# Final output projection moved to a separate PSUM bank, and the hi/lo split of the output-bias matrix moved later on the vector engine

A Trainium2 kernel in raw Bass, reviewed for correctness before it was run.

## The reference

~~~python
import numpy as np
import jax
import jax.numpy as jnp
def _softmax(x, axis=-1):
    return jax.nn.softmax(x, axis=axis)
def _gelu(x):
    return jax.nn.gelu(x, approximate=True)
def _silu(x):
    return jax.nn.silu(x)
def _sigmoid(x):
    return jax.nn.sigmoid(x)
def _layernorm(x, axis=-1, eps=1e-05):
    m = jnp.mean(x, axis=axis, keepdims=True)
    v = jnp.var(x, axis=axis, keepdims=True)
    return (x - m) / jnp.sqrt(v + eps)
def _scatter_add(tgt, idx, src, axis=0):
    return tgt.at[idx].add(src)
def _segment_sum(src, seg, n):
    return jax.ops.segment_sum(src, seg, n)
kernel_name = 'mk_prb_d1_jaxref_r8_3fcf5b'
def setup_inputs(seed: int=0):
    np.random.seed(seed)
    _w = jnp.asarray
    def _L0_attn_setup():
        import math
        import jax, jax.numpy as jnp
        import numpy as np
        NUM_HEADS = 32
        NUM_KV_HEADS = 8
        HEAD_DIM = 128
        HIDDEN = 512
        ROPE_THETA = 500000.0
        ROPE_FACTOR = 8.0
        HIGH_FF = 4.0
        LOW_FF = 1.0
        ORIG_MAX_POS = 1024
        def _llama3_inv_freq():
            inv = 1.0 / ROPE_THETA ** (np.arange(0, HEAD_DIM, 2, dtype=np.float32) / HEAD_DIM)
            wavelen = 2.0 * np.pi / inv
            low_wl = ORIG_MAX_POS / LOW_FF
            high_wl = ORIG_MAX_POS / HIGH_FF
            inv_scaled = np.where(wavelen > low_wl, inv / ROPE_FACTOR, inv)
            smooth = (ORIG_MAX_POS / wavelen - LOW_FF) / (HIGH_FF - LOW_FF)
            smoothed = (1.0 - smooth) / ROPE_FACTOR * inv + smooth * inv
            is_medium = (wavelen <= low_wl) & (wavelen >= high_wl)
            return jnp.asarray(np.where(is_medium, smoothed, inv_scaled), dtype=jnp.float32)
        def _rotate_half(x):
            h = x.shape[-1] // 2
            return jnp.concatenate([-x[..., h:], x[..., :h]], axis=-1)
        key = jax.random.key(seed)
        ks = jax.random.split(key, 5)
        s = 0.02
        return {'x': jax.random.normal(ks[0], (1, 256, HIDDEN), dtype=jnp.float32), 'Wq': jax.random.normal(ks[1], (NUM_HEADS * HEAD_DIM, HIDDEN), dtype=jnp.float32) * s, 'Wk': jax.random.normal(ks[2], (NUM_KV_HEADS * HEAD_DIM, HIDDEN), dtype=jnp.float32) * s, 'Wv': jax.random.normal(ks[3], (NUM_KV_HEADS * HEAD_DIM, HIDDEN), dtype=jnp.float32) * s, 'Wo': jax.random.normal(ks[4], (HIDDEN, NUM_HEADS * HEAD_DIM), dtype=jnp.float32) * s}
    _L0_attn_in = _L0_attn_setup()
    def _L0_ffn_setup():
        import jax, jax.numpy as jnp
        import numpy as np
        DIM = 512
        INTER = 128
        E = 16
        GROUPS = 4
        LIM = 2
        K = 2
        SHARED_INTER = 2 * INTER
        SCALE = 1.0
        key = jax.random.key(seed)
        ks = jax.random.split(key, 16)
        def n(k, shape, s=0.02):
            return jax.random.normal(k, shape, jnp.float32) * s
        return {'x': jax.random.normal(ks[0], (1, 256, DIM), jnp.float32), 'router_w': n(ks[1], (DIM, E)), 'router_b': n(ks[2], (E,)), 'router_bias': n(ks[3], (E,), 1.0), 'ew1': n(ks[4], (E, DIM, INTER)), 'eb1': n(ks[5], (E, INTER)), 'ew2': n(ks[6], (E, DIM, INTER)), 'eb2': n(ks[7], (E, INTER)), 'ew3': n(ks[8], (E, INTER, DIM)), 'eb3': n(ks[9], (E, DIM)), 'sw1': n(ks[10], (DIM, SHARED_INTER)), 'sb1': n(ks[11], (SHARED_INTER,)), 'sw2': n(ks[12], (DIM, SHARED_INTER)), 'sb2': n(ks[13], (SHARED_INTER,)), 'sw3': n(ks[14], (SHARED_INTER, DIM)), 'sb3': n(ks[15], (DIM,))}
    _L0_ffn_in = _L0_ffn_setup()
    _d = {'L0_attn_x': _L0_attn_in['x'], 'L0_attn_Wq': _L0_attn_in['Wq'], 'L0_attn_Wk': _L0_attn_in['Wk'], 'L0_attn_Wv': _L0_attn_in['Wv'], 'L0_attn_Wo': _L0_attn_in['Wo'], 'L0_ffn_router_w': _L0_ffn_in['router_w'], 'L0_ffn_router_b': _L0_ffn_in['router_b'], 'L0_ffn_router_bias': _L0_ffn_in['router_bias'], 'L0_ffn_ew1': _L0_ffn_in['ew1'], 'L0_ffn_eb1': _L0_ffn_in['eb1'], 'L0_ffn_ew2': _L0_ffn_in['ew2'], 'L0_ffn_eb2': _L0_ffn_in['eb2'], 'L0_ffn_ew3': _L0_ffn_in['ew3'], 'L0_ffn_eb3': _L0_ffn_in['eb3'], 'L0_ffn_sw1': _L0_ffn_in['sw1'], 'L0_ffn_sb1': _L0_ffn_in['sb1'], 'L0_ffn_sw2': _L0_ffn_in['sw2'], 'L0_ffn_sb2': _L0_ffn_in['sb2'], 'L0_ffn_sw3': _L0_ffn_in['sw3'], 'L0_ffn_sb3': _L0_ffn_in['sb3']}
    _x0 = _d['L0_attn_x']
    _d['L0_attn_x'] = jax.random.normal(jax.random.fold_in(jax.random.key(seed), 1), (2, 512, 512), dtype=_x0.dtype)
    del _x0
    return _d
def reference(L0_attn_x, L0_attn_Wq, L0_attn_Wk, L0_attn_Wv, L0_attn_Wo, L0_ffn_router_w, L0_ffn_router_b, L0_ffn_router_bias, L0_ffn_ew1, L0_ffn_eb1, L0_ffn_ew2, L0_ffn_eb2, L0_ffn_ew3, L0_ffn_eb3, L0_ffn_sw1, L0_ffn_sb1, L0_ffn_sw2, L0_ffn_sb2, L0_ffn_sw3, L0_ffn_sb3):
    def _L0_attn_ref(x, Wq, Wk, Wv, Wo):
        import math
        import jax, jax.numpy as jnp
        import numpy as np
        NUM_HEADS = 32
        NUM_KV_HEADS = 8
        HEAD_DIM = 128
        HIDDEN = 512
        ROPE_THETA = 500000.0
        ROPE_FACTOR = 8.0
        HIGH_FF = 4.0
        LOW_FF = 1.0
        ORIG_MAX_POS = 1024
        def _llama3_inv_freq():
            inv = 1.0 / ROPE_THETA ** (np.arange(0, HEAD_DIM, 2, dtype=np.float32) / HEAD_DIM)
            wavelen = 2.0 * np.pi / inv
            low_wl = ORIG_MAX_POS / LOW_FF
            high_wl = ORIG_MAX_POS / HIGH_FF
            inv_scaled = np.where(wavelen > low_wl, inv / ROPE_FACTOR, inv)
            smooth = (ORIG_MAX_POS / wavelen - LOW_FF) / (HIGH_FF - LOW_FF)
            smoothed = (1.0 - smooth) / ROPE_FACTOR * inv + smooth * inv
            is_medium = (wavelen <= low_wl) & (wavelen >= high_wl)
            return jnp.asarray(np.where(is_medium, smoothed, inv_scaled), dtype=jnp.float32)
        def _rotate_half(x):
            h = x.shape[-1] // 2
            return jnp.concatenate([-x[..., h:], x[..., :h]], axis=-1)
        B, T, _ = x.shape
        G = NUM_HEADS // NUM_KV_HEADS
        q = jnp.einsum('bth,oh->bto', x, Wq).reshape(B, T, NUM_HEADS, HEAD_DIM).transpose(0, 2, 1, 3)
        k = jnp.einsum('bth,oh->bto', x, Wk).reshape(B, T, NUM_KV_HEADS, HEAD_DIM).transpose(0, 2, 1, 3)
        v = jnp.einsum('bth,oh->bto', x, Wv).reshape(B, T, NUM_KV_HEADS, HEAD_DIM).transpose(0, 2, 1, 3)
        inv_freq = _llama3_inv_freq()
        pos = jnp.arange(T, dtype=jnp.float32)
        freqs = pos[:, None] * inv_freq[None, :]
        emb = jnp.concatenate([freqs, freqs], axis=-1)
        cos, sin = (jnp.cos(emb), jnp.sin(emb))
        q = q * cos + _rotate_half(q) * sin
        k = k * cos + _rotate_half(k) * sin
        qg = q.reshape(B, NUM_KV_HEADS, G, T, HEAD_DIM)
        scale = 1.0 / math.sqrt(HEAD_DIM)
        scores = jnp.einsum('bkgtd,bksd->bkgts', qg, k) * scale
        causal = jnp.tril(jnp.ones((T, T), dtype=bool))
        scores = jnp.where(causal, scores, -jnp.inf)
        attn = jax.nn.softmax(scores, axis=-1)
        out = jnp.einsum('bkgts,bksd->bkgtd', attn, v)
        out = out.reshape(B, NUM_HEADS, T, HEAD_DIM).transpose(0, 2, 1, 3).reshape(B, T, NUM_HEADS * HEAD_DIM)
        return jnp.einsum('bto,ho->bth', out, Wo)
    def _L0_ffn_ref(x, router_w, router_b, router_bias, ew1, eb1, ew2, eb2, ew3, eb3, sw1, sb1, sw2, sb2, sw3, sb3):
        import jax, jax.numpy as jnp
        import numpy as np
        DIM = 512
        INTER = 128
        E = 16
        GROUPS = 4
        LIM = 2
        K = 2
        SHARED_INTER = 2 * INTER
        SCALE = 1.0
        shape = x.shape
        xt = x.reshape(-1, DIM)
        T = xt.shape[0]
        logits = xt @ router_w + router_b
        scores = jax.nn.softmax(logits.astype(jnp.float32), axis=-1) + router_bias
        g = scores.reshape(T, GROUPS, E // GROUPS)
        _, gidx = jax.lax.top_k(g.max(axis=-1), LIM)
        keep = jnp.zeros((T, GROUPS), bool).at[jnp.arange(T)[:, None], gidx].set(True)
        masked = jnp.where(keep[:, :, None], g, -jnp.inf).reshape(T, E)
        _, idx = jax.lax.top_k(masked, K)
        vals = (jnp.take_along_axis(scores, idx, axis=1) * SCALE).astype(x.dtype)
        gate = jnp.zeros((T, E), x.dtype).at[jnp.arange(T)[:, None], idx].add(vals)
        def step(y, p):
            w1, b1, w2, b2, w3, b3, ge = p
            h = jax.nn.silu(xt @ w1 + b1) * (xt @ w2 + b2)
            return (y + ge[:, None] * (h @ w3 + b3), None)
        y, _ = jax.lax.scan(step, jnp.zeros_like(xt), (ew1, eb1, ew2, eb2, ew3, eb3, gate.T))
        z = jax.nn.silu(xt @ sw1 + sb1) * (xt @ sw2 + sb2) @ sw3 + sb3
        return (y + z).reshape(shape)
    x = L0_attn_x
    xn = _layernorm(x, axis=-1)
    x = x + _L0_attn_ref(xn, L0_attn_Wq, L0_attn_Wk, L0_attn_Wv, L0_attn_Wo) + _L0_ffn_ref(xn, L0_ffn_router_w, L0_ffn_router_b, L0_ffn_router_bias, L0_ffn_ew1, L0_ffn_eb1, L0_ffn_ew2, L0_ffn_eb2, L0_ffn_ew3, L0_ffn_eb3, L0_ffn_sw1, L0_ffn_sb1, L0_ffn_sw2, L0_ffn_sb2, L0_ffn_sw3, L0_ffn_sb3)
    return x
_drawn_inputs = setup_inputs
def setup_inputs(seed=0):
    import zlib
    import numpy as np
    out = dict(_drawn_inputs(seed))
    spreads = {}
    factors = {'L0_attn_Wq': 4.271,
     'L0_attn_Wk': 4.181,
     'L0_ffn_router_w': 8.0,
     'L0_ffn_router_b': 184.084,
     'L0_ffn_eb1': 8.0,
     'L0_ffn_eb2': 8.0,
     'L0_ffn_sb1': 36.075,
     'L0_ffn_sb2': 34.934,
     'L0_ffn_sb3': 2.862}
    for name, (base, spread) in spreads.items():
        noise = np.random.default_rng([zlib.crc32(name.encode()), seed]).standard_normal(out[name].shape)
        drawn = base * np.exp(spread * noise) if base else spread * noise
        out[name] = jnp.asarray(drawn.astype(out[name].dtype))
    for name, factor in factors.items():
        out[name] = (out[name] * factor).astype(out[name].dtype)
    return out
~~~

## The kernel before

This version passed the check below.

Parts that the change does not touch are left out, as marked.

~~~python
from contextlib import ExitStack
import numpy as np
import concourse.bass as bass
from concourse import mybir
F32 = mybir.dt.float32
F32R = mybir.dt.float32r
BF16 = mybir.dt.bfloat16
ALU = mybir.AluOpType
ACT = mybir.ActivationFunctionType
AX_X = mybir.AxisListType.X
P = 128
B, T, D = 2, 512, 512
TB = T // P
NB = B * TB
HC = D // P
HEADS, KV = 32, 8
G = HEADS // KV
E, GROUPS, TOPG, TOPK = 16, 4, 2, 2
EG = E // GROUPS
SLOTS = E + 2
PAIRS = SLOTS // 2
EPS = 1e-5
BIG = 3.0e38
MASKED = -1.0e38
TR_BANKS, ROUTE_BANK, GATE_BANKS = (5, 6, 0, 1), 7, (1, 3)
LT_BANKS = (3, 4)
UP_BANKS, LIN_BANKS, DOWN_BANKS = (0, 1), (2, 3), (4, 5, 6, 7)
B3_BANKS = UP_BANKS + LIN_BANKS
S_BANKS, PROJ_BANK, OUT_BANK, PT_BANKS, OT_BANK = (0, 1, 2), 3, 4, (5, 6), 7
FIRST_Q_BANKS, FIRST_KV_BANKS, FIRST_KT_BANK = (0, 1, 4, 5), (2, 3), 6
SHARE = [((0, 1), (2, 3)), ((0, 1), (2, 3)), ((0,), (1,), (2,), (3,)), ((0,), (1,), (2,), (3,))]
HALVES = [((0,), (1,)), ((0,), (1,)), ((0, 1), (2, 3)), ((0, 1), (2, 3))]
USES = 12
USE0 = [0, 2, 4, 8]
TRS = 10
TR0 = [0, 1, 3, 6]
Q_SLOT, Q_ORDER = (4, 0, 1, 3), (1, 2, 5, 6)
K_SLOT, K_ORDER, V_SLOT, V_ORDER = 2, 3, 4, 4
def wait_count(eng, sem, value):
    if not isinstance(value, int) or value > 0:
        eng.wait_ge(sem, value)
def count(per_step, g, b, k):
    return (2 * per_step) * g + (per_step * b + k)
def block_before(g, b, i, n=1):
    i -= n
    return (g, b, i) if i >= 0 else (g, 0, i + TB) if b else (g - 1, 1, i + TB)
def build(nc, x, wq, wk, wv, wo, experts, eb3, router_w, router_b, router_bias,
          q_cos, q_sin, k_rot, out):
    gate_rows = nc.dram_tensor("gate_rows", (E, B * T), F32).ap()
    xt = x.rearrange("(n p) d -> n p d", p=P)
    ot = out.rearrange("(n p) d -> n p d", p=P)
    with ExitStack() as ctx:
        def sb(name, shape, dt=F32, stack=ctx):
            return stack.enter_context(nc.sbuf_tensor(name, shape, dt))
        def sem(name):
            return ctx.enter_context(nc.semaphore(name))
# ... lines 57 to 65 left out
        bank = [ctx.enter_context(nc.psum_tensor(f"bank{i}", [P, 512], F32)) for i in range(8)]
# ... lines 67 to 93 left out
        gT_lo = sb("gT_lo", [P, B * T], F32R, early)
        b3 = sb("b3", [P, D], stack=early)
        b3_hi = sb("b3_hi", [P, D], F32R, early)
        b3_lo = sb("b3_lo", [P, D], F32R, early)
        eraw = sb("eraw", [P, 2, 3 * D + 2], stack=early)
        ew_hi = sb("ew_hi", [P, 2, 3, D], F32R, early)
# ... lines 100 to 148 left out
        pT_psum, pT_hi_ok, pT_split, pv_done = (sem(n) for n in ("pT_psum", "pT_hi_ok", "pT_split", "pv_done"))
        oT_hi_ok, oT_split, o_psum, o_added = (sem(n) for n in ("oT_hi_ok", "oT_split", "o_psum", "o_added"))
        stored = sem("stored")
        pool_free = sem("pool_free")
        block = ctx.enter_context(nc.Block())
        EXPERTS_DONE = NB * PAIRS
        @block.sync
        def _(sp):
# ... lines 157 to 163 left out
            sp.wait_ge(b3_zero, 1)
            sp.dma_start(b3[0:E + 1, :], eb3).then_inc(small_in, 16)
            for s in range(2):
                sp.dma_start(eraw[:, s, :], experts[s]).then_inc(eraw_in[s], 16)
# ... lines 168 to 193 left out
            def key_head(g, more):
# ... lines 195 to 199 left out
                if more:
# ... lines 201 to 210 left out
                    load(V_SLOT, row(wv, g + 1))
            with sp.Fori(0, KV - 1) as g:
                key_head(g, True)
            key_head(KV - 1, False)
            for n in range(NB):
                sp.wait_ge(o_added, 8 * (KV - 1) + n + 1)
                sp.dma_start(ot[n], y[:, n, :]).then_inc(stored, 16)
            sp.wait_ge(stored, 16 * NB)
        @block.gpsimd
        def _(pool):
# ... lines 221 to 233 left out
            def split(hi, lo, src, hi_ok, lo_ok, n):
                nc.gpsimd.tensor_scalar(hi, src, 1.0, 1.0, ALU.mult, ALU.mult).then_inc(hi_ok, 1)
                pool.wait_ge(hi_ok, n)
                nc.gpsimd.tensor_tensor(lo, src, hi.bitcast(F32), ALU.subtract).then_inc(lo_ok, 1)
            def expert_weights(q):
                for s in range(2):
# ... lines 240 to 256 left out
            def add_q(g, b, h):
                pool.wait_ge(q_turned, count(4, g, b, h + 1))
                wait_count(pool, q_split, count(4, g, b, h))
                nc.gpsimd.tensor_tensor(rot[:, 2, :], rot[:, 0, :], rot[:, 1, :], ALU.add).then_inc(q_summed, 1)
            def add_k(g, b, i):
                pool.wait_ge(k_turned, count(2, g, b, i + 1))
                nc.gpsimd.tensor_tensor(ksum[:, 2 * i:2 * i + 2, :], krot[:, 0], krot[:, 1], ALU.add)\
                    .then_inc(k_summed, 1)
            def split_q(g, h, used):
# ... lines 266 to 291 left out
            def step(g, b, more):
                ng, nb = (g, 1) if b == 0 else (g + 1, 0)
                feeds = more or b == 0
                for i in range(TB):
# ... lines 296 to 302 left out
                    if more:
# ... lines 304 to 311 left out
                        if (b, i) == (1, 0):
                            split_q(g + 1, 3, count(4, g, 1, 4))
            with pool.Fori(0, KV - 1) as g:
                step(g, 0, True)
                step(g, 1, True)
            step(KV - 1, 0, False)
            step(KV - 1, 1, False)
        @block.scalar
        def _(act):
# ... lines 321 to 351 left out
            def hi_q(g, b, h):
                act.wait_ge(q_summed, count(4, g, b, h + 1))
                nc.scalar.activation(q_hi[:, b, h, :], rot[:, 2, :], ACT.Copy).then_inc(q_hi_ok, 1)
            def hi_v(g, b, i, at=PROJ_BANK):
                act.wait_ge(k_turned, count(2, g, b, i + 1))
                if i == 0:
                    wait_count(act, pv_done, count(TRS, g, b, TR0[TB - 1] + 2 - 2 * TRS))
                src = bank[at].rearrange("p (n k o) -> p n k o", n=2, k=2)[:, :, 1, :]
                nc.scalar.activation(v_hi[:, b, 2 * i:2 * i + 2, :], src, ACT.Copy).then_inc(v_hi_ok, 1)
            def hi_kT(g, b, at=PROJ_BANK):
                act.wait_ge(kT_psum, count(1, g, b, 1))
                nc.scalar.activation(kT_hi[:, b, :], bank[at][:, :], ACT.Copy).then_inc(kT_hi_ok, 1)
            def exps(g, b, i, m):
                use = USE0[i] + m
# ... lines 366 to 371 left out
                last.then_inc(exps_ok, 1)
            def hi_oT(pg, pb, pi):
                act.wait_ge(pv_done, count(TRS, pg, pb, TR0[pi] + pi + 1))
                wait_count(act, o_psum, count(4 * G, pg, pb, G * (pi - 1)))
                nc.scalar.activation(oT_hi[:, pi % 2], bank[OT_BANK].rearrange("p (h t) -> p h t", h=G), ACT.Copy)\
                    .then_inc(oT_hi_ok, 1)
            def hi_pT(g, b, n):
# ... lines 379 to 393 left out
            def slot(g, b, i, more, begun):
                following = (g, 1) if b == 0 else (g + 1, 0)
                feeds = more or b == 0
                last = block_before(g, b, i)
                values = [last[:2] + (TR0[last[2]] + j,) for j in range(last[2] + 1)] if begun else []
                if i == 0 and not begun:
                    exps(g, b, 0, 0)
# ... lines 401 to 443 left out
            key_head(0, True, first=True)
            with act.Fori(1, KV - 1) as g:
                key_head(g, True)
            key_head(KV - 1, False)
            for j in range(TB):
                hi_pT(KV - 1, 1, TR0[TB - 1] + j)
            hi_oT(KV - 1, 1, TB - 1)
        @block.vector
        def _(dve):
            done = [0]
            def link(ins):
                done[0] += 1
                ins.then_inc(chain, 1)
                dve.wait_ge(chain, done[0])
            nc.vector.memset(b3[:, :], 0.0).then_inc(b3_zero, 1)
            link(nc.vector.memset(gates[:, :, :], 0.0))
            link(nc.vector.memset(gates[:, :, E:SLOTS], 1.0))
            for n in range(NB):
                dve.wait_ge(x_in[n], 16)
                last = nc.vector.bn_stats(stats[:, n, :], y[:, n, :])
            link(last)
            for n in range(NB):
                last = nc.vector.bn_aggr(mv[:, n, :], stats[:, n, :])
            link(last)
            var, std, inv, tmp = (lnt[:, k, :] for k in range(4))
            nc.vector.tensor_scalar(var, mv[:, :, 1], EPS, None, ALU.add).then_inc(var_ready, 1)
            dve.wait_ge(std_ready, 1)
            link(nc.vector.reciprocal(inv, std))
            link(nc.vector.tensor_tensor(tmp, inv, inv, ALU.mult))
            link(nc.vector.tensor_tensor(tmp, tmp, var, ALU.mult))
            link(nc.vector.tensor_scalar(tmp, tmp, -0.5, 1.5, ALU.mult, ALU.add))
            link(nc.vector.tensor_tensor(inv, inv, tmp, ALU.mult))
            for n in range(NB):
                nc.vector.tensor_scalar(xn[:, n, :], y[:, n, :], mv[:, n, 0:1], inv[:, n:n + 1],
                                        ALU.subtract, ALU.mult).then_inc(xn_ready, 1)
            dve.wait_ge(small_in, 64)
            link(nc.vector.tensor_copy(rw_hi[:, :, :], rw[:, :, :]))
            nc.vector.tensor_tensor(rw_lo[:, :, :], rw[:, :, :], rw_hi[:, :, :].bitcast(F32), ALU.subtract)\
                .then_inc(rw_ok, 1)
            link(nc.vector.tensor_copy(b3_hi[:, :], b3[:, :]))
            link(nc.vector.tensor_tensor(b3_lo[:, :], b3[:, :], b3_hi[:, :].bitcast(F32), ALU.subtract))
            for n in range(B * HC):
                c, b = n % HC, n // HC
                span = slice(b * T, (b + 1) * T)
                dve.wait_ge(xT_hi_ok, n + 1)
                nc.vector.tensor_tensor(xT_lo[:, c, span], bank[TR_BANKS[n % 4]][:, :], xT_hi[:, c, span].bitcast(F32),
                                        ALU.subtract).then_inc(xT_ok, 1)
            def hidden(q, t):
                s, b = t % 2, t // 2
                h = hid[:, t % 2, :]
                dve.wait_ge(up_psum, 4 * q + (t + 1))
                if b == 0:
                    if isinstance(q, int):
                        dve.wait_ge(ones_ok, 1)
                    else:
                        dve.wait_ge(gate_in[s], 16 * q)
                nc.vector.scalar_tensor_tensor(h, bank[LIN_BANKS[t % 2]][:, :], ebias[:, s, 1:2],
                                               gate[:, s, b * T:(b + 1) * T], ALU.add, ALU.mult).then_inc(lin_ok, 1)
                dve.wait_ge(lin_ok, 4 * q + (t + 1))
                dve.wait_ge(silu_ok, 4 * q + (t + 1))
                nc.vector.tensor_tensor(h, h, act_out[:, t % 2, :], ALU.mult).then_inc(h_ok, 1)
                dve.wait_ge(h_hi_ok, 4 * q + (t + 1))
                nc.vector.tensor_tensor(h_lo[:, s, b, :], h, h_hi[:, s, b, :].bitcast(F32), ALU.subtract)\
                    .then_inc(h_split, 1)
            def over_blocks(row):
# ... lines 509 to 512 left out
            logits = bank[ROUTE_BANK][:, 0:NB * E].rearrange("p (n e) -> p n e", n=NB)
            link(nc.vector.tensor_tensor(score, logits, over_blocks(rb[:, 0, :]), ALU.add))
            link(nc.vector.tensor_reduce(red[:, 0, :], score, AX_X, ALU.max))
            nc.vector.tensor_tensor(score, score, over_experts(red[:, 0, :]), ALU.subtract).then_inc(shifted_ok, 1)
            dve.wait_ge(exp_ok, 1)
            link(nc.vector.tensor_reduce(red[:, 1, :], score, AX_X, ALU.add))
            link(nc.vector.reciprocal(red[:, 2, :], red[:, 1, :]))
            link(nc.vector.tensor_tensor(score, score, over_experts(red[:, 2, :]), ALU.mult))
            link(nc.vector.tensor_tensor(score, score, over_blocks(rb[:, 1, :]), ALU.add))
            def top(result, v, n, k, between=lambda t: None):
                v_i = v.unsqueeze(3).broadcast_to([P, NB, n, n])
                v_j = v.unsqueeze(2).broadcast_to([P, NB, n, n])
                more, same = beat[:, 0, :, 0:n, 0:n], beat[:, 1, :, 0:n, 0:n]
                link(nc.vector.tensor_tensor(more, v_j, v_i, ALU.is_gt))
                link(nc.vector.tensor_tensor(same, v_j, v_i, ALU.is_equal))
                between(1)
                link(nc.vector.tensor_tensor(same, same, before[:, 0:n, 0:n].unsqueeze(1).broadcast_to([P, NB, n, n]),
                                             ALU.mult))
                link(nc.vector.tensor_tensor(more, more, same, ALU.add))
                between(2)
                link(nc.vector.tensor_reduce(result, more, AX_X, ALU.add))
                link(nc.vector.tensor_scalar(result, result, float(k), None, ALU.is_lt))
            dve.wait_ge(consts, 8)
            in_groups = score.rearrange("p n (g e) -> p n g e", g=GROUPS)
            link(nc.vector.tensor_reduce(grp[:, 0], in_groups, AX_X, ALU.max))
            top(grp[:, 1], grp[:, 0], GROUPS, TOPG)
            link(nc.vector.tensor_scalar(grp[:, 2], grp[:, 1], -1.0, BIG, ALU.add, ALU.mult))
            masked_groups = masked.rearrange("p n (g e) -> p n g e", g=GROUPS)
            link(nc.vector.tensor_tensor(masked_groups, in_groups,
                                         grp[:, 1].unsqueeze(3).broadcast_to([P, NB, GROUPS, EG]), ALU.mult))
            link(nc.vector.tensor_tensor(masked_groups, masked_groups,
                                         grp[:, 2].unsqueeze(3).broadcast_to([P, NB, GROUPS, EG]), ALU.add))
            hidden(0, 0)
            top(chosen, masked, E, TOPK, between=lambda t: hidden(0, t))
            nc.vector.tensor_tensor(gates[:, :, 0:E], score, chosen, ALU.mult).then_inc(gates_ok, 1)
            def add_down(q, b):
                for k in range(TB):
                    n = TB * b + k
                    dve.wait_ge(down_psum, 8 * q + (n + 1))
                    nc.vector.tensor_tensor(y[:, n, :], y[:, n, :], bank[DOWN_BANKS[n % 4]][:, :], ALU.add)\
                        .then_inc(down_added, 1)
            hidden(0, 3)
            dve.wait_ge(gT_copied, 1)
            link(nc.vector.tensor_copy(gT_hi[:, :], gT[:, :]))
            nc.vector.tensor_tensor(gT_lo[:, :], gT[:, :], gT_hi[:, :].bitcast(F32), ALU.subtract).then_inc(gT_ok, 1)
            add_down(0, 0)
            with dve.Fori(1, PAIRS) as q:
                hidden(q, 0)
                hidden(q, 1)
                add_down(q - 1, 1)
                hidden(q, 2)
                hidden(q, 3)
                add_down(q, 0)
            dve.wait_ge(down_added, EXPERTS_DONE - TB)
            for n in range(NB):
                dve.wait_ge(b3_psum, n + 1)
                nc.vector.tensor_tensor(y[:, n, :], y[:, n, :], bank[B3_BANKS[n % 4]][:, :], ALU.add)\
                    .then_inc(b3_added, 1)
            dve.wait_ge(b3_added, NB)
            add_down(PAIRS - 1, 1)
            dve.wait_ge(tables_in, 48)
            def turn_q1(g, b, h, at=PROJ_BANK):
                dve.wait_ge(q_psum, count(4, g, b, h + 1))
                wait_count(dve, q_summed, count(4, g, b, h))
                nc.vector.tensor_tensor(rot[:, 0, :], bank[at][:, :], qc[:, :], ALU.mult)
            def turn_q2(g, b, h, at=PROJ_BANK):
                q = bank[at]
                nc.vector.tensor_tensor(rot[0:64, 1, :], q[64:128, :], qs[64:128, :], ALU.mult)
                nc.vector.tensor_tensor(rot[64:128, 1, :], q[0:64, :], qs[0:64, :], ALU.mult).then_inc(q_turned, 1)
            def lo_q(g, b, h):
                dve.wait_ge(q_hi_ok, count(4, g, b, h + 1))
                nc.vector.tensor_tensor(q_lo[:, b, h, :], rot[:, 2, :], q_hi[:, b, h, :].bitcast(F32), ALU.subtract)\
                    .then_inc(q_split, 1)
            def turn_k(g, b, i, at=PROJ_BANK):
                k = bank[at].rearrange("p (n k f o) -> p n k f o", n=2, k=2, f=2)[:, :, 0]
                table = kr[:, 2 * i:2 * i + 2]
                one, two = (krot[:, m].rearrange("p n (f o) -> p n f o", f=2) for m in range(2))
# ... lines 590 to 593 left out
                nc.vector.tensor_tensor(two[:, :, 1, :], k[:, :, 0, :], table[:, :, 2, :], ALU.mult)\
                    .then_inc(k_turned, 1)
            def lo_v(g, b, i, at=PROJ_BANK):
                src = bank[at].rearrange("p (n k o) -> p n k o", n=2, k=2)[:, :, 1, :]
                dve.wait_ge(v_hi_ok, count(2, g, b, i + 1))
                nc.vector.tensor_tensor(v_lo[:, b, 2 * i:2 * i + 2, :], src, v_hi[:, b, 2 * i:2 * i + 2, :].bitcast(F32),
                                        ALU.subtract).then_inc(v_split, 1)
            def lo_kT(g, b, at=PROJ_BANK):
                dve.wait_ge(kT_hi_ok, count(1, g, b, 1))
                nc.vector.tensor_tensor(kT_lo[:, b, :], bank[at][:, :], kT_hi[:, b, :].bitcast(F32),
                                        ALU.subtract).then_inc(kT_split, 1)
            def maxima(g, b, i, m):
                heads = SHARE[i][m]
                use, k = USE0[i] + m, len(heads)
                s = bank[S_BANKS[use % 3]][:, :].rearrange("p (k s) -> p k s", k=k)[:, :, 0:P * (i + 1)]
                dve.wait_ge(s_psum, count(USES, g, b, use + 1))
                col = G * i + heads[0]
                nc.vector.tensor_reduce(nmax[:, col:col + k], s, AX_X, ALU.max, negate=True).then_inc(max_ok, 1)
            def inverse_sums(g, b, i):
                dve.wait_ge(exps_ok, count(USES, g, b, USE0[i] + len(SHARE[i])))
                nc.vector.reciprocal(rsum[:, G * i:G * i + G], psum_row[:, G * i:G * i + G]).then_inc(rsum_ok, 1)
            def lo_oT(pg, pb, pi):
                dve.wait_ge(oT_hi_ok, count(4, pg, pb, pi + 1))
                nc.vector.tensor_tensor(oT_lo[:, pi % 2], bank[OT_BANK].rearrange("p (h t) -> p h t", h=G),
                                        oT_hi[:, pi % 2].bitcast(F32), ALU.subtract).then_inc(oT_split, 1)
            def add_out(pg, pb, pi):
                dve.wait_ge(o_psum, count(4 * G, pg, pb, G * (pi + 1)))
                n = TB * pb + pi
                nc.vector.tensor_tensor(y[:, n, :], y[:, n, :], bank[OUT_BANK][:, :], ALU.add).then_inc(o_added, 1)
            def lo_pT(g, b, n):
                dve.wait_ge(pT_hi_ok, count(TRS, g, b, n + 1))
                nc.vector.tensor_tensor(pT_lo[:, n % 2, :], bank[PT_BANKS[n % 2]][:, :],
                                        pT_hi[:, n % 2, :].bitcast(F32), ALU.subtract).then_inc(pT_split, 1)
            turn_k(0, 0, 0, FIRST_KV_BANKS[0])
            lo_v(0, 0, 0, FIRST_KV_BANKS[0])
            turn_k(0, 0, 1, FIRST_KV_BANKS[1])
            lo_v(0, 0, 1, FIRST_KV_BANKS[1])
            for h in range(G):
                turn_q1(0, 0, h, FIRST_Q_BANKS[h])
                turn_q2(0, 0, h, FIRST_Q_BANKS[h])
                if h > 0:
                    lo_q(0, 0, h - 1)
                if h == 2:
                    lo_kT(0, 0, FIRST_KT_BANK)
                dve.wait_ge(q_turned, h + 1)
                wait_count(dve, q_split, h)
                nc.vector.tensor_tensor(rot[:, 2, :], rot[:, 0, :], rot[:, 1, :], ALU.add).then_inc(q_summed, 1)
            lo_q(0, 0, TB - 1)
            def lo_wo(g, c):
                dve.wait_ge(wo_hi_ok, 4 * g + (c + 1))
                nc.vector.tensor_tensor(wo_lo[:, c, :], raw[:, c, :], wo_hi[:, c, :].bitcast(F32),
                                        ALU.subtract).then_inc(wo_split, 1)
            def slot(g, b, i, more, begun, begun2):
                following = (g, 1) if b == 0 else (g + 1, 0)
                feeds = more or b == 0
                last = block_before(g, b, i)
                values = [last[:2] + (TR0[last[2]] + j,) for j in range(last[2] + 1)] if begun else []
                if feeds and i == 1:
                    turn_q1(*following, 0)
# ... lines 653 to 702 left out
                if feeds and i == 3:
                    turn_q1(*following, 3)
                    turn_q2(*following, 3)
                if begun:
                    lo_oT(*last)
                if b == 0 and i == 1:
                    lo_wo(g, 2)
                    lo_wo(g, 3)
                if begun2:
                    add_out(*block_before(g, b, i, 2))
            def key_head(g, more, first=False):
                for n in range(B * TB):
                    slot(g, n // TB, n % TB, more, n > 0 or not first, n > 1 or not first)
            key_head(0, True, first=True)
            with dve.Fori(1, KV - 1) as g:
                key_head(g, True)
            key_head(KV - 1, False)
            for j in range(TB):
                lo_pT(KV - 1, 1, TR0[TB - 1] + j)
            add_out(KV - 1, 1, TB - 2)
            lo_oT(KV - 1, 1, TB - 1)
            add_out(KV - 1, 1, TB - 1)
        @block.tensor
        def _(pe):
            def product(dst, terms, stop=True):
                for k, (a_hi, a_lo, c_hi, c_lo) in enumerate(terms):
                    nc.tensor.matmul(dst, a_lo, c_hi, start=k == 0, stop=False)
                    nc.tensor.matmul(dst, a_hi, c_lo, start=False, stop=False)
                    last = nc.tensor.matmul(dst, a_hi, c_hi, start=False, stop=stop and k == len(terms) - 1)
                return last
            pe.wait_ge(consts, 8)
            for n in range(B * HC):
                c, b = n % HC, n // HC
                pe.wait_ge(xn_ready, TB * (b + 1))
                wait_count(pe, xT_ok, n - 3)
                for k in range(TB):
                    last = nc.tensor.transpose(bank[TR_BANKS[n % 4]][:, k * P:(k + 1) * P],
                                               xn[:, TB * b + k, c * P:(c + 1) * P], ident[:, :])
                last.then_inc(xT_psum, 1)
            pe.wait_ge(rw_ok, 1)
            pe.wait_ge(xT_ok, B * HC)
            for b in range(B):
                span = slice(b * T, (b + 1) * T)
# ... lines 746 to 763 left out
            def output_biases():
# ... lines 765 to 767 left out
                for n in range(NB):
                    cols = slice(n * P, (n + 1) * P)
                    wait_count(pe, b3_added, n - 3)
                    product(bank[B3_BANKS[n % 4]][:, :],
                            [(gT_hi[:, cols], gT_lo[:, cols], b3_hi[:, :], b3_lo[:, :])]).then_inc(b3_psum, 1)
            def up(q, t):
                s, b = t % 2, t // 2
# ... lines 775 to 812 left out
            down(PAIRS - 1, 1)
            def project_q(g, b, h, c, weights, at=None):
                span = slice(b * T, (b + 1) * T)
                if c == 0 and weights:
                    pe.wait_ge(w_split, 6 * g + Q_ORDER[h])
                if c == 0 and at is None:
                    if h < 2:
                        pe.wait_ge(v_split, count(2, g, b, h + 1))
                    elif h == 2:
                        pe.wait_ge(kT_split, count(1, g, b, 1))
                    else:
                        pe.wait_ge(q_turned, count(4, g, b, 3))
                q, col = bank[PROJ_BANK if at is None else at][:, :], slice(c * P, (c + 1) * P)
                nc.tensor.matmul(q, wq_lo[:, h, col], xT_hi[:, c, span], start=c == 0, stop=False)
                nc.tensor.matmul(q, wq_hi[:, h, col], xT_lo[:, c, span], start=False, stop=False)
                last = nc.tensor.matmul(q, wq_hi[:, h, col], xT_hi[:, c, span], start=False, stop=c == HC - 1)
                if c == HC - 1:
                    last.then_inc(q_psum, 1)
            def project_kv(g, b, i, k, weights, at=None):
                if weights and k == 0:
                    pe.wait_ge(w_split, 6 * g + V_ORDER)
                if at is None and k == 0:
                    pe.wait_ge(q_turned, count(4, g, b, i))
                n = TB * b + 2 * i + k
                cols = slice(n * P, (n + 1) * P)
                last = product(bank[PROJ_BANK if at is None else at][:, k * 2 * P:(k + 1) * 2 * P],
                               [(xT_hi[:, c, cols], xT_lo[:, c, cols],
                                 wkv_hi[:, c].rearrange("p k o -> p (k o)"),
                                 wkv_lo[:, c].rearrange("p k o -> p (k o)")) for c in range(HC)])
                if k == 1:
                    last.then_inc(kv_psum, 1)
            def transpose_k(g, b, at=None):
                if at is None:
                    pe.wait_ge(q_turned, count(4, g, b, 2))
                pe.wait_ge(k_summed, count(2, g, b, 2))
                for k in range(TB):
                    last = nc.tensor.transpose(bank[PROJ_BANK if at is None else at][:, k * P:(k + 1) * P], ksum[:, k, :], ident[:, :])
                last.then_inc(kT_psum, 1)
            def scores(g, b, i, half):
# ... lines 852 to 865 left out
                        last = nc.tensor.matmul(s[:, diagonal:diagonal + P], ident16[:, :], causal[:, :],
                                                start=False, stop=True)
                    last.then_inc(s_psum, 1)
            def transpose_p(g, b, i, j):
                n = TR0[i] + j
                if j == 0:
                    pe.wait_ge(prob_ok, count(4, g, b, i + 1))
                wait_count(pe, pT_split, count(TRS, g, b, n - 1))
                for h in range(G):
                    last = nc.tensor.transpose(bank[PT_BANKS[n % 2]][:, h * P:(h + 1) * P],
                                               prob[:, i % 2, h, j * P:(j + 1) * P], ident[:, :])
                last.then_inc(pT_psum, 1)
            def values(g, b, i, j):
                n = TR0[i] + j
                pe.wait_ge(pT_split, count(TRS, g, b, n + 1))
                if j == 0:
                    wait_count(pe, oT_split, count(4, g, b, i))
                a_hi, a_lo, c_hi, c_lo = v_hi[:, b, j, :], v_lo[:, b, j, :], pT_hi[:, n % 2, :], pT_lo[:, n % 2, :]
                nc.tensor.matmul(bank[OT_BANK][:, :], a_lo, c_hi, start=j == 0, stop=False)
                nc.tensor.matmul(bank[OT_BANK][:, :], a_hi, c_lo, start=False, stop=False)
                nc.tensor.matmul(bank[OT_BANK][:, :], a_hi, c_hi, start=False, stop=j == i).then_inc(pv_done, 1)
            def project_out(pg, pb, pi, h, wo_of=None):
                if wo_of is not None:
                    pe.wait_ge(wo_split, 4 * wo_of + (h + 1))
                if h == 0:
                    pe.wait_ge(oT_split, count(4, pg, pb, pi + 1))
                    wait_count(pe, o_added, count(4, pg, pb, pi))
                dst, k = bank[OUT_BANK][:, :], pi % 2
                nc.tensor.matmul(dst, oT_lo[:, k, h], wo_hi[:, h, :], start=h == 0, stop=False)
                nc.tensor.matmul(dst, oT_hi[:, k, h], wo_lo[:, h, :], start=False, stop=False)
                last = nc.tensor.matmul(dst, oT_hi[:, k, h], wo_hi[:, h, :], start=False, stop=h == G - 1)
                last.then_inc(o_psum, 1)
            pe.wait_ge(b3_added, NB)
            project_kv(0, 0, 0, 0, True, FIRST_KV_BANKS[0])
            project_kv(0, 0, 0, 1, True, FIRST_KV_BANKS[0])
            for h in range(G):
                if h == 0:
                    project_kv(0, 0, 1, 0, True, FIRST_KV_BANKS[1])
                    project_kv(0, 0, 1, 1, True, FIRST_KV_BANKS[1])
                if h == 2:
                    pe.wait_ge(down_added, EXPERTS_DONE)
                    transpose_k(0, 0, FIRST_KT_BANK)
                for c in range(HC):
                    project_q(0, 0, h, c, True, FIRST_Q_BANKS[h])
            def slot(g, b, i, more, begun, begun2):
                ng, nb = (g, 1) if b == 0 else (g + 1, 0)
                last, last2 = block_before(g, b, i), block_before(g, b, i, 2)
                steps_q, steps_kv, steps_out = [], [], []
                if more or b == 0:
                    steps_q = [lambda c=c: project_q(ng, nb, i, c, b == 1) for c in range(HC)]
                    if i < 2:
                        steps_kv = [lambda k=k: project_kv(ng, nb, i, k, b == 1, None if begun else PROJ_BANK)
                                    for k in range(2)]
                    elif i == 2:
                        steps_kv = [lambda: transpose_k(ng, nb)]
                if begun2:
                    wo_of = g if b == 0 and i == 2 else None
                    steps_out = [lambda h=h: project_out(*last2, h, wo_of) for h in range(G)]
                out, kv, q = steps_out, steps_kv, steps_q
                if i == 0 and not begun:
# ... lines 926 to 931 left out
                elif i == 2:
                    ahead, between, rest = [], [out[:2], kv], out[2:] + q
                else:
                    ahead, between, rest = [], [out[:1], q[:1], q[1:]], out[1:]
                n = last[2] + 1 if begun else 0
                scores(g, b, i, 0)
                for j in range(min(2, n)):
# ... lines 939 to 949 left out
                for work in rest:
                    work()
            def key_head(g, more, first=False):
                for n in range(B * TB):
                    slot(g, n // TB, n % TB, more, n > 0 or not first, n > 1 or not first)
            key_head(0, True, first=True)
            with pe.Fori(1, KV - 1) as g:
                key_head(g, True)
            key_head(KV - 1, False)
            last = (KV - 1, 1, TB - 1)
            project_out(KV - 1, 1, TB - 2, 0)
            project_out(KV - 1, 1, TB - 2, 1)
            transpose_p(*last, 0)
            transpose_p(*last, 1)
            project_out(KV - 1, 1, TB - 2, 2)
            for j in range(TB):
                values(*last, j)
                if j + 2 < TB:
                    transpose_p(*last, j + 2)
            project_out(KV - 1, 1, TB - 2, 3)
            for h in range(G):
                project_out(*last, h)
def rotary_tables():
    half = P // 2
    inv = 1.0 / 500000.0 ** (np.arange(0, P, 2, dtype=np.float32) / P)
    wavelen = 2.0 * np.pi / inv
    scaled = np.where(wavelen > 1024.0, inv / 8.0, inv)
    smooth = (1024.0 / wavelen - 1.0) / (4.0 - 1.0)
    smoothed = (1.0 - smooth) / 8.0 * inv + smooth * inv
    medium = (wavelen <= 1024.0) & (wavelen >= 256.0)
    freq = np.where(medium, smoothed, scaled).astype(np.float32)
    angle = np.arange(T, dtype=np.float32)[:, None] * freq[None, :]
    cos, sin = np.cos(angle), np.sin(angle)
    scale = np.float32(1.0 / np.sqrt(P))
    q_cos = np.concatenate([cos.T, cos.T]) * scale
    q_sin = np.concatenate([sin.T, -sin.T]) * scale
    k_rot = np.stack([cos, -sin, sin], axis=1).reshape(TB, P, 3, half).transpose(1, 0, 2, 3)
    return [np.ascontiguousarray(a, dtype=np.float32) for a in (q_cos, q_sin, k_rot)]
def kernel(L0_attn_x, L0_attn_Wq, L0_attn_Wk, L0_attn_Wv, L0_attn_Wo, L0_ffn_router_w, L0_ffn_router_b,
           L0_ffn_router_bias, L0_ffn_ew1, L0_ffn_eb1, L0_ffn_ew2, L0_ffn_eb2, L0_ffn_ew3, L0_ffn_eb3,
           L0_ffn_sw1, L0_ffn_sb1, L0_ffn_sw2, L0_ffn_sb2, L0_ffn_sw3, L0_ffn_sb3):
    import concourse.bacc as bacc
    from concourse.bass_utils import run_bass_kernel_spmd
# ... lines 993 to 1005 left out
    arrays = {
        "x": np.asarray(L0_attn_x).reshape(B * T, D),
        "wq": heads(L0_attn_Wq, HEADS),
        "wk": heads(L0_attn_Wk, KV),
        "wv": heads(L0_attn_Wv, KV),
        "wo": np.asarray(L0_attn_Wo).T.reshape(HEADS, P, D),
        "experts": np.concatenate([rows(w1), rows(w2), w3, b1[:, :, None], b2[:, :, None]], axis=2),
        "eb3": np.concatenate([np.asarray(L0_ffn_eb3), np.asarray(L0_ffn_sb3)[None]]),
        "router_w": np.asarray(L0_ffn_router_w),
        "router_b": np.asarray(L0_ffn_router_b),
# ... lines 1016 to 1022 left out
    args = [nc.dram_tensor(k, a.shape, mybir.dt.from_np(a.dtype), kind="ExternalInput").ap()
            for k, a in arrays.items()]
    result = nc.dram_tensor("result", (B * T, D), F32, kind="ExternalOutput").ap()
# ... lines 1026 to 1029 left out
~~~

## The change

The last block's output projection now accumulates in bank 3, which the query, key and value projections have finished with by then. The tensor engine therefore need not wait for the previous block's result to be added out of bank 4. The two vector operations that split `b3` into `b3_hi` and `b3_lo` leave the start-up path, where they delayed the `xT` transposes, and run after the first expert pair's hidden work. They still come before the gate split that the output-bias matmuls wait for.

~~~diff
--- before.py
+++ after.py
@@ -27,8 +27,9 @@
 UP_BANKS, LIN_BANKS, DOWN_BANKS = (0, 1), (2, 3), (4, 5, 6, 7)
 B3_BANKS = UP_BANKS + LIN_BANKS
 S_BANKS, PROJ_BANK, OUT_BANK, PT_BANKS, OT_BANK = (0, 1, 2), 3, 4, (5, 6), 7
 FIRST_Q_BANKS, FIRST_KV_BANKS, FIRST_KT_BANK = (0, 1, 4, 5), (2, 3), 6
+LAST_OUT_BANK = 3
 SHARE = [((0, 1), (2, 3)), ((0, 1), (2, 3)), ((0,), (1,), (2,), (3,)), ((0,), (1,), (2,), (3,))]
 HALVES = [((0,), (1,)), ((0,), (1,)), ((0, 1), (2, 3)), ((0, 1), (2, 3))]
 USES = 12
 USE0 = [0, 2, 4, 8]
@@ -479,10 +480,8 @@
             dve.wait_ge(small_in, 64)
             link(nc.vector.tensor_copy(rw_hi[:, :, :], rw[:, :, :]))
             nc.vector.tensor_tensor(rw_lo[:, :, :], rw[:, :, :], rw_hi[:, :, :].bitcast(F32), ALU.subtract)\
                 .then_inc(rw_ok, 1)
-            link(nc.vector.tensor_copy(b3_hi[:, :], b3[:, :]))
-            link(nc.vector.tensor_tensor(b3_lo[:, :], b3[:, :], b3_hi[:, :].bitcast(F32), ALU.subtract))
             for n in range(B * HC):
                 c, b = n % HC, n // HC
                 span = slice(b * T, (b + 1) * T)
                 dve.wait_ge(xT_hi_ok, n + 1)
@@ -551,8 +550,10 @@
                     dve.wait_ge(down_psum, 8 * q + (n + 1))
                     nc.vector.tensor_tensor(y[:, n, :], y[:, n, :], bank[DOWN_BANKS[n % 4]][:, :], ALU.add)\
                         .then_inc(down_added, 1)
             hidden(0, 3)
+            link(nc.vector.tensor_copy(b3_hi[:, :], b3[:, :]))
+            link(nc.vector.tensor_tensor(b3_lo[:, :], b3[:, :], b3_hi[:, :].bitcast(F32), ALU.subtract))
             dve.wait_ge(gT_copied, 1)
             link(nc.vector.tensor_copy(gT_hi[:, :], gT[:, :]))
             nc.vector.tensor_tensor(gT_lo[:, :], gT[:, :], gT_hi[:, :].bitcast(F32), ALU.subtract).then_inc(gT_ok, 1)
             add_down(0, 0)
@@ -615,12 +616,12 @@
             def lo_oT(pg, pb, pi):
                 dve.wait_ge(oT_hi_ok, count(4, pg, pb, pi + 1))
                 nc.vector.tensor_tensor(oT_lo[:, pi % 2], bank[OT_BANK].rearrange("p (h t) -> p h t", h=G),
                                         oT_hi[:, pi % 2].bitcast(F32), ALU.subtract).then_inc(oT_split, 1)
-            def add_out(pg, pb, pi):
+            def add_out(pg, pb, pi, at=OUT_BANK):
                 dve.wait_ge(o_psum, count(4 * G, pg, pb, G * (pi + 1)))
                 n = TB * pb + pi
-                nc.vector.tensor_tensor(y[:, n, :], y[:, n, :], bank[OUT_BANK][:, :], ALU.add).then_inc(o_added, 1)
+                nc.vector.tensor_tensor(y[:, n, :], y[:, n, :], bank[at][:, :], ALU.add).then_inc(o_added, 1)
             def lo_pT(g, b, n):
                 dve.wait_ge(pT_hi_ok, count(TRS, g, b, n + 1))
                 nc.vector.tensor_tensor(pT_lo[:, n % 2, :], bank[PT_BANKS[n % 2]][:, :],
                                         pT_hi[:, n % 2, :].bitcast(F32), ALU.subtract).then_inc(pT_split, 1)
@@ -720,9 +721,9 @@
             for j in range(TB):
                 lo_pT(KV - 1, 1, TR0[TB - 1] + j)
             add_out(KV - 1, 1, TB - 2)
             lo_oT(KV - 1, 1, TB - 1)
-            add_out(KV - 1, 1, TB - 1)
+            add_out(KV - 1, 1, TB - 1, LAST_OUT_BANK)
         @block.tensor
         def _(pe):
             def product(dst, terms, stop=True):
                 for k, (a_hi, a_lo, c_hi, c_lo) in enumerate(terms):
@@ -883,15 +884,16 @@
                 a_hi, a_lo, c_hi, c_lo = v_hi[:, b, j, :], v_lo[:, b, j, :], pT_hi[:, n % 2, :], pT_lo[:, n % 2, :]
                 nc.tensor.matmul(bank[OT_BANK][:, :], a_lo, c_hi, start=j == 0, stop=False)
                 nc.tensor.matmul(bank[OT_BANK][:, :], a_hi, c_lo, start=False, stop=False)
                 nc.tensor.matmul(bank[OT_BANK][:, :], a_hi, c_hi, start=False, stop=j == i).then_inc(pv_done, 1)
-            def project_out(pg, pb, pi, h, wo_of=None):
+            def project_out(pg, pb, pi, h, wo_of=None, at=None):
                 if wo_of is not None:
                     pe.wait_ge(wo_split, 4 * wo_of + (h + 1))
                 if h == 0:
                     pe.wait_ge(oT_split, count(4, pg, pb, pi + 1))
-                    wait_count(pe, o_added, count(4, pg, pb, pi))
-                dst, k = bank[OUT_BANK][:, :], pi % 2
+                    if at is None:
+                        wait_count(pe, o_added, count(4, pg, pb, pi))
+                dst, k = bank[OUT_BANK if at is None else at][:, :], pi % 2
                 nc.tensor.matmul(dst, oT_lo[:, k, h], wo_hi[:, h, :], start=h == 0, stop=False)
                 nc.tensor.matmul(dst, oT_hi[:, k, h], wo_lo[:, h, :], start=False, stop=False)
                 last = nc.tensor.matmul(dst, oT_hi[:, k, h], wo_hi[:, h, :], start=False, stop=h == G - 1)
                 last.then_inc(o_psum, 1)
@@ -967,9 +969,9 @@
                 if j + 2 < TB:
                     transpose_p(*last, j + 2)
             project_out(KV - 1, 1, TB - 2, 3)
             for h in range(G):
-                project_out(*last, h)
+                project_out(*last, h, at=LAST_OUT_BANK)
 def rotary_tables():
     half = P // 2
     inv = 1.0 / 500000.0 ** (np.arange(0, P, 2, dtype=np.float32) / P)
     wavelen = 2.0 * np.pi / inv
~~~

## The check

The check is the build for the chip, then a run in the instruction-level simulator with its race detector on. The run must end, and the outputs must be finite and agree with the reference within bounds. The ways it can end:

A. it passes
B. a data race: two accesses to the same memory (SBUF, PSUM or DRAM) that nothing orders, a PSUM bank conflict among them
C. a semaphore race: a wait that different increments can meet, or an increment or clear that is not ordered with a wait and can change what the wait sees
D. deadlock or hang: instructions wait on each other for ever, whether the build finds the cycle, the simulator stops, or the run times out
E. NaN or inf turns up in an output or on the way
F. wrong values: finite, but they differ from the reference by more than the check allows
G. a read of memory that was never written or still holds another tile's data, or an access out of bounds
H. the build refuses the kernel: no space, an operand or instruction that the hardware rules do not allow, or a check of the builder such as low-precision accumulation
I. the chip stops the program with an error

## The review, before the run

**Bank 3 before the last projection (least trusted).** `LAST_OUT_BANK = 3` is `PROJ_BANK`.
- The tensor engine fills bank 3 in a slot only under `if more or b == 0`. For `key_head(KV - 1, False)` this means only b = 0. The last fill is `project_q(7, 1, 3, c)` in slot (7, 0, 3), closed by `stop=c == HC - 1`. All of b = 1 leaves bank 3 idle.
- The last reader is the vector engine's `turn_q1(*following, 3)` and `turn_q2(*following, 3)` in slot (7, 0, 3). They raise `q_turned` to 56+4+4 = 64.
- The earlier ACT and DVE reads of bank 3 in `hi_v`, `lo_v`, `hi_kT` and `lo_kT` are closed by `v_split` and `kT_split`, which `project_q` waits on for h < 2 and h = 2.
- The new write still follows `pe.wait_ge(oT_split, count(4, pg, pb, pi + 1))`, which is 64. The 64th increment is `lo_oT(KV - 1, 1, TB - 1)`, far behind that `turn_q2` in the vector queue. A second path runs `q_turned`, `add_q`, `hi_q`, `lo_q`, `q_split`, then the scores of head 7, b = 1. The `scores` wait is elided, but the first path suffices.

**The dropped `o_added` wait.** It was `o_added >= 56+4+3 = 63`, protecting bank 4. The last group no longer writes bank 4, so the reason is gone. The vector tail also issues `add_out(KV - 1, 1, TB - 2)` before `lo_oT` of the last block, so `oT_split` = 64 already follows that add.

**Reader of the new bank.** `add_out(..., TB - 1, LAST_OUT_BANK)` waits for `o_psum` >= 224+16+16 = 256, which is the final matmul of h = 3. The previous `add_out` waits for 252 and reads bank 4. Producer and consumer name the same bank in both calls. Other callers keep `OUT_BANK` by default, and the positional `project_out(*last2, h, wo_of)` call still matches the signature.

**Accumulation.** `start=h == 0` on a full [128, 512] output restarts all of bank 3. The Trainium skill's PSUM page says a first matmul clears the written-bits of its bank over the quadrants it writes, so the old query data cannot leak in. No other group is open there.

**Counts.** Increments of `o_psum` (256), `o_added` (64) and `oT_split` (64) are unchanged. SP's waits `8 * (KV - 1) + n + 1` run from 57 to 64 and are met by vector increments in order.

**Tail deadlock.** The tensor engine finishes the TB-2 projection (252), DVE adds it and runs `lo_oT`, and the tensor engine passes 64. There is no cycle.

**`oT_hi`/`oT_lo` reuse.** `hi_oT` for pi = 3 waits for `o_psum` >= 248, so block 1 of that parity is finished. This is untouched.

**The `b3` split.** Its input is complete, because `dve.wait_ge(small_in, 64)` is still earlier in the queue and the zero fill is ordered by `b3_zero`. The consumer, `output_biases`, also reads `gT_lo`. That is written after both `b3` links and raises `gT_ok`, and each link makes DVE wait for its own completion. The entry waits of `output_biases` are elided, but any wait that makes `gT_lo` safe covers `b3_hi` and `b3_lo`.

**The `chain` semaphore.** `link` numbers operations as they are traced and both places are outside loops, so the values stay consecutive. `rw_lo` is no longer followed at once by a link, but its only visible consumer is the tensor engine through `rw_ok`.

**Longer life of `b3`.** It sits in the `early` stack between `gT_lo` and `b3_hi`, both live until the output biases near the end of the experts. A later overlay that reached `b3` during pair 0 would have to avoid its neighbours. This is a small residual doubt because the allocation of the overlay is not shown.

**Deadlock from the move.** The two operations wait for nothing external and only delay `gT_ok` slightly.

**Numerics, shapes, dtypes.** The operands and summation order are the same. Bank 3 has bank 4's shape and type.

Chances: A 93%, B 3%, C 1%, D 1%, E 0.3%, F 0.7%, G 0.5%, H 0.4%, I 0.1%.

Forecast: A.

## The result

The version passed the check.

## Which parts matter

Each of these was run through the same check:

- the change without its part at lines 892 to 971 (from `wait_count(pe, o_added, count(4, pg, pb, pi))`) of the kernel before: gave wrong values ("output 0 (2, 512, 512): relative error 6.393e-01 (under 2e-2 is asked for); farthest at (1, 479, 172): 8.186034202575684 for -0.6657779216766357")

## Why

**Both ends of the last block name the same bank.** The tensor engine writes with `project_out(*last, h, at=LAST_OUT_BANK)`, and the vector engine reads with `add_out(KV - 1, 1, TB - 1, LAST_OUT_BANK)`. The run with a part left out decides this place. It kept the vector half and took out the tensor half, so the last block was again accumulated in bank 4 while the add read bank 3.

That run gave wrong values, farthest at (1, 479, 172). Row 479 of batch 1 is block 4 + 479 // 128 = 7, which is exactly the `y[:, 7, :]` that the last `add_out` updates. The add still waited for `o_psum` >= 224 + 32 = 256 and got it, because the count does not know which bank was written. Bank 3 presumably still held the last finished query projection. The text of that run names only wrong values, so a balanced count is no proof here.

**Bank 3 is free when the last block is written.** Slots feed bank 3 only under `if more or b == 0`. In `key_head(KV - 1, False)` the last fill is therefore the query projection of h = 3 for (7, 1), made in slot (7, 0, 3). Its reader there is `turn_q1(*following, 3)` and `turn_q2(*following, 3)`, which brings `q_turned` to 56 + 4 + 4 = 64.

The new write waits at `pe.wait_ge(oT_split, count(4, pg, pb, pi + 1))`, which is 64. The increment that meets it is `lo_oT(KV - 1, 1, TB - 1)` in the vector tail, after all the slots. A bank whose reads neither this wait nor an earlier wait of the tensor engine already followed would have needed an order of its own.

**The skipped wait guards only bank 4.** It stood for `o_added` >= 63. Bank 4 gets no later write, so nothing can overwrite block 6's sum before it is added. The vector tail also runs `add_out(KV - 1, 1, TB - 2)` before the last `lo_oT`, so `oT_split` = 64 already comes after that add. As the code stands, the skipped wait was already implied by the one before it, so skipping it should remove no real delay on this path; no timing is shown.

**Fresh accumulation.** `start=h == 0` on the first matmul overwrites the whole [128, 512] bank. With False there, the sum could have been added onto the old query data. That was not run.

**The moved `b3` split.** Its input is ready: `dve.wait_ge(small_in, 64)` stays earlier in the vector queue. Each `link` waits for its own operation, and both still stand before the instruction that raises `gT_ok`. The bias product reads `gT_lo` together with `b3_hi` and `b3_lo`, so an entry wait that makes `gT_lo` safe covers all three. Placed after the `gT_ok` increment, the two operations would not have been covered by a wait on `gT_ok` alone. That was not run.

**Counts.** `o_psum`, `o_added` and `oT_split` get as many increments as before. `chain` keeps consecutive numbers because `done[0]` counts in code order and both sites lie outside loops.

**Not settled.** The `b3` half was never run by itself. The entry waits of `output_biases` and the memory that later reuses the `early` tensors are among the lines left out, so the pass alone speaks for them.

## On a chip

No run on a chip is shown, nor any timing, so neither a gain nor agreement on silicon follows from the pass. The code orders the reuse of bank 3 by a semaphore raised later in the same vector queue. The Trainium skill's PSUM page says two engines on one bank and quadrant at once raise a collision error and can corrupt data, so that order has to hold on silicon as well.

## The review in hindsight

The forecast was right. The deciding step was to find the last fill and the last read of bank 3 in slot (7, 0, 3), and to set that read before the increment that brings `oT_split` to 64. The line "Producer and consumer name the same bank in both calls" names the very condition that the run with the tensor half left out breaks.

One point about speed, which the check does not test, was left unsaid. The intent says the tensor engine "need not wait for the previous block's result", while the review's own text shows that `oT_split` = 64 already comes after that add. Together the two statements mean that the skipped wait was implied, so going by these waits the new bank does not by itself shorten this path.

For the `b3` half, the review argued correctly from the order of the vector queue, with the entry waits of `output_biases` left out above.

## What to carry to other kernels

When an accumulation moves to another PSUM bank, check that every writer and reader of that group moved together. Semaphore counts can balance while the reader takes old finite data from the wrong bank, and in the run above this showed up as wrong values. For the borrowed bank, find its last fill and last read, and name the wait that puts the new first write after them. Also check that the first matmul there starts a fresh accumulation: the PSUM page says one that does not will add wherever the written-bits are set.
